# A change to a kernel

A Trainium2 kernel in raw Bass for eight cores. Each change is traced through the code before it is run; then its result is given, and at the end why.

## The inputs

From the reference program:

~~~python
kernel_name = 'mk_prb_d1_jaxref_1024_49d7ec'
~~~

The reference program's inputs, by name, type and shape, before any split over the cores:

~~~text
L0_attn_x: float32 [8, 2048, 1024]
L0_attn_norm_w: float32 [1024]
L0_attn_v_w: float32 [1024, 1024]
L0_attn_v_b: float32 [1024]
L0_attn_mx_w: float32 [3200, 1024]
L0_attn_mx_b: float32 [3200]
L0_attn_h_w: float32 [1024, 1024]
L0_attn_h_b: float32 [1024]
L0_attn_gamma: float32 [2, 128]
L0_attn_beta: float32 [2, 128]
L0_attn_alpha_rb: float32 [1, 128]
L0_attn_beta_rb: float32 [1, 128]
L0_attn_xproj_w: float32 [96, 1024]
L0_attn_dt_w: float32 [1024, 64]
L0_attn_dt_b: float32 [1024]
L0_attn_A_log: float32 [1024, 16]
L0_attn_D_p: float32 [1024]
L0_ffn_gate_w: float32 [1024, 64]
L0_ffn_shared_gate_w: float32 [1024, 1]
L0_ffn_shared_gate_up_w: float32 [1024, 4096]
L0_ffn_shared_down_w: float32 [2048, 1024]
L0_ffn_expert_gate_up_w: float32 [64, 1024, 1024]
L0_ffn_expert_down_w: float32 [64, 512, 1024]
~~~

## The kernel

This version passes the check below. Parts that the changes do not touch are left out, as marked.

~~~python
import numpy as np
import ml_dtypes
import concourse.bass as bass
import concourse.mybir as mybir
from concourse.bass import IndirectOffsetOnAxis
from concourse.bass_utils import run_bass_kernel_spmd
from contextlib import ExitStack
F32 = mybir.dt.float32
BF16 = mybir.dt.bfloat16
U32 = mybir.dt.uint32
AF = mybir.ActivationFunctionType
OP = mybir.AluOpType
AX = mybir.AxisListType
NCORES = 8
B, L, D = 8, 2048, 1024
# ... lines 16 to 18 left out
E = 64
CAP = 512
# ... lines 21 to 25 left out
NO = L // 128
DROP = 65536.0
def _host_arrays(inputs):
# ... lines 29 to 47 left out
    be = np.asarray(inputs["L0_attn_beta_rb"], f32).reshape(ZDIM)
# ... lines 49 to 54 left out
    a["sel"] = np.tile(np.eye(32, dtype=f32), (3, 1)).astype(ml_dtypes.bfloat16)
# ... lines 56 to 67 left out
    a["identity"] = np.eye(128, dtype=f32)
    a["identity_bf"] = np.eye(128, dtype=ml_dtypes.bfloat16)
    a["ones_f"] = np.ones((128, 128), f32)
# ... lines 71 to 77 stand in the diff
    ang = np.arange(L, dtype=np.float64)[:, None] * freqs[None, :]
    a["cos2"] = asc(np.concatenate([np.cos(ang).T, np.cos(ang).T], 0).astype(f32))
    a["sin2"] = asc(np.concatenate([-np.sin(ang).T, np.sin(ang).T], 0).astype(f32))
    return a
class Region:
    def __init__(self, tensor, start, words):
        self.t, self.off, self.end = tensor, start, start + words
    def raw(self, words):
        a = self.t[:, self.off:self.off + words]
        self.off += (words + 15) & ~15
        assert self.off <= self.end, (self.off, self.end)
        return a
    def f32(self, *shape):
        a = self.raw(int(np.prod(shape)))
        return a.rearrange("p (a c) -> p a c", a=shape[0]) if len(shape) == 2 else a
    def u32(self, *shape):
        return self.raw(int(np.prod(shape))).bitcast(U32)
    def bf(self, *shape):
        n = int(np.prod(shape))
        a = self.raw((n + 1) // 2).bitcast(BF16)[:, :n]
        return a.rearrange("p (a c) -> p a c", a=shape[0]) if len(shape) == 2 else a
def build_program():
# ... lines 100 to 103 left out
    def S(name):
        if name not in sem_table:
            sem_table[name] = spare.pop(0) if spare else stk.enter_context(nc.semaphore(name))
        return sem_table[name]
    din = {}
    def dram_in(name, shape, dt=F32):
        din[name] = nc.dram_tensor(name, list(shape), dt, kind="ExternalInput").ap()
        return din[name]
    x_own = dram_in("x_own", (L, D))
    for i in range(NCORES):
        dram_in(f"xr{i}", (1024, 2048))
    for nm, shp in [
# ... lines 116 to 121 left out
        ("gate_w", (128, 8 * E)), ("sg_w", (128, 8)), ("sgu_w", (16 * 128, 8 * 256)), ("sdown_w", (ISH, D)),
# ... lines 123 to 135 stand in the diff
    xn_own_d = dram_t("xn_own_d", (L, D), BF16)
    xn2T_d = dram_t("xn2T_d", (D, L))
    base_d = dram_t("base_d", (L, D))
    rT_d = dram_t("rT_d", (D, L))
    mxT_d = dram_t("mxT_d", (D, L), BF16)
    v_d = dram_t("v_d", (L, D), BF16)
    gtab_d = dram_t("gtab_d", (E * CAP, 1), U32)
    out_all = dram_t("out_all", (E * CAP, D), BF16)
    L_d = dram_t("L_d", (D, L))
    psum = stk.enter_context(nc.psum_tensor("psum", [128, 4096], F32))
    pb = [psum[:, i * 512:(i + 1) * 512] for i in range(8)]
    AR = 50688
    ar = stk.enter_context(nc.sbuf_tensor("ar", [128, AR], F32))
    def small(name, shape, dt=F32):
        return stk.enter_context(nc.sbuf_tensor(name, list(shape), dt))
    consts = []
# ... lines 152 to 155 left out
    c_ident = const("identity", (128, 128))
# ... lines 157 to 176 left out
    norm_w = const("norm_w", (128, 8))
# ... lines 178 to 180 left out
    s_rstd = s_rs[:, 0:NO]
    s_s2 = s_rs[:, NO:2 * NO]
    s_rp1 = s_rs[:, 2 * NO:3 * NO]
    s_nmr = small("s_nmr", (128, NO))
    s_qg = small("s_qg", (128, 1))
    s_qb = small("s_qb", (128, 1))
    s_gx = small("s_gx", (128, NO * 8), U32)
# ... lines 188 to 191 left out
    A = Region(ar, 0, AR - 1024)
    s_onesf = A.f32(128)
    s_onesb = c_onesb[:, :]
    s_tri = A.bf(128)
    s_before = A.bf(7, 128)
    s_gate = A.f32(8, E)
    s_gwc = A.bf(8, E)
    s_sgw = A.bf(8)
# ... lines 200 to 203 left out
    s_xnT = A.bf(8, L)
    at_x2T = A.off
    s_x2T = A.bf(8, L)
    at_xc = A.off
    s_xc = [A.f32(8, 512) for _ in range(2)]
    at_x2c = A.off
    s_x2c = A.f32(8, 512)
    at_vw = A.off
    s_vw = A.bf(8, D)
# ... lines 213 to 225 stand in the diff
    s_dg = [A.f32(128) for _ in range(6)]
    s_m8 = A.f32(8, 8)
    s_m8o = A.f32(NO, 8)
    s_ixo = A.u32(NO * 8)
# ... lines 230 to 232 left out
    s_masko = A.bf(NO, E)
    s_bse = A.f32(E)
    s_e512 = A.f32(E)
    s_pf = s_rep
    s_V = Region(ar, at_xnb, NO * E).f32(NO, E)
# ... lines 238 to 240 left out
    s_e8 = Region(ar, at_dg + 512, NO * 8).f32(NO, 8)
    s_ws = A.f32(NO)
    s_sg = A.f32(NO)
# ... lines 244 to 249 stand in the diff
    s_sdw = o.bf(16, D)
    o = Region(ar, at_x2c, 4096)
    s_wgu = [o.bf(8, 256) for _ in range(4)]
# ... lines 253 to 275 stand in the diff
    turn = {}
    for what, i in SEQ:
        if what in ("XP", "V", "UP", "DN"):
# ... lines 279 to 285 left out
    with nc.Block() as block:
# ... lines 287 to 289 left out
        def store_ln(s, i):
# ... lines 291 to 313 stand in the diff
            s.dma_start(out=s_before, in_=din["before"].rearrange("p (b c) -> p b c", b=7)).then_inc(S("const_in"), 16)
# ... lines 315 to 332 stand in the diff
                    if i >= 2:
                        s.wait_ge(S("pair_free"), turn["DN", i - 2] + 1)
                    s.dma_start(out=s_xb[i % 2], in_=x_own[i * 128:(i + 1) * 128, :]).then_inc(S(f"xb_in{i % 2}"), 16)
                    if i >= 1:
                        store_dn(s, i - 1)
            store_dn(s, NO - 1)
# ... lines 339 to 344 stand in the diff
        def _(g):
            g.dma_start(out=s_xt[0], in_=din["xr0"][0:128, :].rearrange("p (c t) -> p c t", c=8)).then_inc(S("xt_in0"), 16)
            g.dma_start(out=w_xp, in_=din["xproj_wT"].rearrange("(hc p) f -> p hc f", p=128)).then_inc(S("w_in"), 16)
# ... lines 348 to 357 stand in the diff
                if what == "R":
                    while loaded < min(64, 4 * i + 8):
                        if loaded >= 4:
                            g.wait_ge(S("r_pe"), loaded - 3)
                        b, q = divmod(loaded, 8)
# ... lines 363 to 374 stand in the diff
                elif what == "UP":
                    hf, f, sd = i
                    if hf == 0 and f == 0 and sd == 0:
                        g.wait_ge(S("v_pe"), NO)
                        g.wait_ge(S("xp_pe"), NXP)
                        g.dma_start(out=s_sdw, in_=din["sdown_w"].rearrange("(c p) d -> p c d", p=128)).then_inc(S("sdw_in"), 16)
                    u = 16 * hf + f + 3
                    if sd == 1 and 4 <= u < 32:
# ... lines 383 to 397 stand in the diff
            for h in range(8):
                mm = t.matmul(pb[6][:, 0:E], s_onesf, s_gate[:, h, :], start=(h == 0), stop=(h == 7))
            mm.then_inc(S("gm_pe"), 1)
            for what, i in SEQ:
# ... lines 402 to 425 stand in the diff
                        count_pe(t, i - 1)
                elif what == "XP":
                    n = turn[what, i]
# ... lines 429 to 436 stand in the diff
                    for h in range(8):
# ... lines 438 to 447 stand in the diff
                    t.wait_ge(S("xp_act"), i + 1)
                    for q in range(4):
                        n = turn[what, (i, q)]
                        free_pair(t, n)
                        for m in range(2):
                            mm = t.matmul(PAIR[n % 2][m][:, :], w_dt[0:64, 2 * q + m, :], s_dtin[0:64, i * 512:(i + 1) * 512],
                                          start=True, stop=True)
                        mm.then_inc(S("dt_pe"), 1)
# ... lines 456 to 467 left out
                elif what == "UP":
# ... lines 469 to 475 left out
                    for m in range(2):
                        for h in range(8):
                            mm = t.matmul(PAIR[n % 2][m][:, :], s_wgu[u % 4][:, h, m * 128:(m + 1) * 128], s_xnT[:, h, cols],
                                          start=(h == 0), stop=(h == 7))
                    mm.then_inc(S("up_pe"), 1)
                elif what == "DN":
# ... lines 482 to 486 left out
                    for d in range(2):
                        for f in range(16):
                            mm = t.matmul(PAIR[n % 2][d][:, :], s_act[:, f, (i % 8) * 128:(i % 8 + 1) * 128],
                                          s_sdw[:, f, d * 512:(d + 1) * 512], start=(f == 0), stop=(f == 15))
# ... lines 491 to 509 stand in the diff
                if what == "ST":
                    a.wait_ge(S("rr_dve"), i + 1)
                    c4 = slice(4 * i, 4 * i + 4)
                    a.activation(s_rs[:, 0:2 * NO].rearrange("p (a c) -> p a c", a=2)[:, :, c4], s_rr[:, :, c4], AF.Sqrt).then_inc(S("sq_act"), 1)
# ... lines 514 to 536 stand in the diff
                    a.wait_ge(S("xp_pe"), i + 1)
# ... lines 538 to 544 stand in the diff
                    for q in range(4):
# ... lines 546 to 549 left out
                        for m in range(2):
                            g8 = 2 * q + m
                            op = a.activation(s_xc[i % 2][:, g8, :], PAIR[n % 2][m][:, :], AF.Sigmoid, scale=-1.0,
                                              bias=s_ndtb[:, g8:g8 + 1])
# ... lines 554 to 571 left out
                elif what == "UP":
# ... lines 573 to 578 stand in the diff
                elif what == "DN":
                    a.wait_ge(S(f"xb_in{i % 2}"), 16 * (i // 2 + 1))
                    a.activation(s_xb[i % 2], s_xb[i % 2], AF.Identity, bias=s_nmr[:, i:i + 1],
                                 scale=s_rp1[:, i:i + 1]).then_inc(S("xb_act"), 1)
                elif what == "FW":
                    a.wait_ge(S("nb_dve"), 1)
                    for k in range(NO):
                        op = a.activation(s_e8[:, k, :], s_m8o[:, k, :], AF.Exp, bias=s_nb[:, k:k + 1],
                                          scale=s_rstd[:, k:k + 1], accum_out=s_ws[:, k:k + 1])
# ... lines 588 to 592 left out
        def _(v):
            chain = S("dve_chain")
            n = 0
            v.wait_ge(S("const_in"), 16 * NC)
            v.tensor_scalar(s_ndtb[:, :], dt_b[:, :], -1.0, None, OP.mult).then_inc(S("ndtb"), 1)
            v.tensor_scalar(s_qg[:, :], g0[:, :], sc128, None, OP.mult)
            v.tensor_scalar(s_qb[:, :], b0[:, :], sc128, None, OP.mult)
            v.tensor_scalar(s_e512, c_iota64[:, :], 512.0, None, OP.mult)
            v.wait_ge(S("gm_pe"), 1)
            v.scalar_tensor_tensor(s_gwc, pb[6][:, 0:E].unsqueeze(1).broadcast_to([128, 8, E]), -1.0 / D, s_gate,
                                   OP.mult, OP.add).then_inc(S("gwc"), 1)
# ... lines 604 to 612 stand in the diff
                        n += 1
                    v.wait_ge(chain, n)
                    c4 = slice(4 * i, 4 * i + 4)
                    mean = s_mv[:, c4, 0]
                    var = s_mv[:, c4, 1]
                    v.tensor_scalar(s_tmp[:, c4], var, EPS, None, OP.add).then_inc(chain, 1)
# ... lines 619 to 626 left out
                    v.tensor_scalar(s_tmp[:, c4], s_tmp[:, c4], EPS, None, OP.add).then_inc(chain, 1)
# ... lines 628 to 631 left out
                    v.tensor_scalar(s_rp1[:, c4], s_rstd[:, c4], 1.0, None, OP.add).then_inc(chain, 1)
# ... lines 633 to 656 stand in the diff
                    for j in range(8):
                        v.max(m8[:, j, :], pl[:, j * E:(j + 1) * E]).then_inc(chain, 1)
                    n += 8
                    v.wait_ge(chain, n)
                    for j in range(8):
                        v.match_replace(s_rep[:, j * E:(j + 1) * E], m8[:, j, :], pl[:, j * E:(j + 1) * E], -3e38).then_inc(chain, 1)
# ... lines 663 to 703 left out
                elif what == "DN":
# ... lines 705 to 707 left out
                    if i == 0:
                        v.wait_ge(S("sg_act"), 1)
                    if i >= 2:
                        v.wait_ge(S(f"bo_out{i % 2}"), 16 * (i // 2))
                    for d in range(2):
                        cols = slice(d * 512, (d + 1) * 512)
                        op = v.scalar_tensor_tensor(s_bo[i % 2][:, cols], PAIR[nn % 2][d][:, :], s_sg[:, i:i + 1],
# ... lines 715 to 744 stand in the diff
                        q = 8 * i + j
                        if j >= 2:
                            v.wait_ge(chain, n - 1)
                        v.scalar_tensor_tensor(s_sc[j % 2], c_iota64[:, :], s_ixf[:, q:q + 1], s_V[:, i, :],
                                               OP.is_equal, OP.mult, accum_out=s_slot[:, q:q + 1]).then_inc(chain, 1)
                        n += 1
                    v.wait_ge(chain, n)
                    v.tensor_copy(s_gx[:, 8 * i:8 * i + 8], s_slot[:, 8 * i:8 * i + 8]).then_inc(S("gx"), 1)
                elif what == "FW":
# ... lines 754 to 761 left out
                    v.scalar_tensor_tensor(s_w8[:, :], s_slot, DROP, s_e8.rearrange("p k j -> p (k j)"),
                                           OP.is_lt, OP.mult).then_inc(chain, 1)
                    n += 1
    A = Region(ar, 0, AR - 1024)
# ... lines 766 to 769 left out
    s_xB = A.f32(1024)
# ... lines 771 to 778 stand in the diff
    s_eact = [A.bf(4, 512) for _ in range(2)]
# ... lines 780 to 785 stand in the diff
    PB, PC = psum[:, 0:1024], psum[:, 1024:2048]
    PG, PU, PT, PO = pb[4], pb[5], pb[6], pb[7]
    def scan_step(r):
        ph, q = divmod(r, 64)
        nn, g = divmod(q, 4)
        gh, c2 = divmod(ph, 2)
        return ph, c2, nn, g, (4 * gh + g) * NST + nn
    with nc.Block() as block:
        def load_uL(s, ph):
            gh, c2 = divmod(ph, 2)
            cols = slice(c2 * 1024, (c2 + 1) * 1024)
# ... lines 797 to 904 left out
        def _(s):
            for sem in of_first:
                s.sem_clear(sem)
            for half in range(2):
                if half:
                    s.wait_ge(S("gt_pe"), half)
                s.dma_start(out=s_gtraw, in_=gtab_d[half * 16384:(half + 1) * 16384, :].rearrange(
                    "(g i) x -> g (i x)", g=128)).then_inc(S("gt_in"), 16)
# ... lines 913 to 918 stand in the diff
# ... lines 919 to 924 left out
            gather(g, last, 0)
            for ex in range(E):
                if ex + 1 < E:
                    gather(g, last, ex + 1)
# ... lines 929 to 934 stand in the diff
# ... lines 935 to 937 left out
                t.transpose(PT[:, 0:128], s_gtraw.bitcast(F32), c_ident[:, :]).then_inc(S("gt_pe"), 1)
# ... lines 939 to 1000 left out
        def _(v):
# ... lines 1002 to 1004 left out
            for r in range(NU):
# ... lines 1006 to 1032 left out
                v.tensor_tensor(s_hy, s_hh, PC, OP.mult).then_inc(S("scan_hy"), 1)
# ... lines 1034 to 1036 left out
                    v.wait_ge(S("scan_cry"), 64 * (ph // 2 + 1))
# ... lines 1038 to 1064 stand in the diff
    s_xh = [A.f32(512) for _ in range(2)]
# ... lines 1066 to 1069 left out
    s_snm = A.f32(NO)
# ... lines 1071 to 1089 stand in the diff
    PU, PH, PC, PT = pb[4], pb[5], pb[6], pb[7]
    NP1 = 36
    TBN = [0]
    for ib in range(NO):
        TBN.append(TBN[-1] + (2 if ib >= 8 else 1))
    ORDER = []
    for G in range(5):
# ... lines 1097 to 1105 left out
    with nc.Block() as block:
        def load_g(s, G):
            s.dma_start(out=s_mxT[0], in_=mxT_d.rearrange("(g p) t -> p g t", p=128)[
                :, :, G * 512:(G + 1) * 512]).then_inc(S("mxg_in"), 16)
        def store(s, q):
            i, d = divmod(q, 2)
            s.wait_ge(S("fin"), q + 1)
            s.dma_start(out=y_out[i * 128:(i + 1) * 128, d * 512:(d + 1) * 512], in_=s_o[q % 2]).then_inc(S(f"y_out{q % 2}"), 16)
# ... lines 1114 to 1121 stand in the diff
            s.dma_start(out=s_bs[1][0:1, :], in_=din["hb_row"][:, 512:1024]).then_inc(S("brow_in"), 16)
            for cc in range(4):
                if cc:
                    s.wait_ge(S("rot"), 4 * cc)
                s.dma_start(out=s_csn, in_=din["cos2"][:, cc * 512:(cc + 1) * 512]).then_inc(S("cs_in"), 16)
                s.dma_start(out=s_sn2, in_=din["sin2"][:, cc * 512:(cc + 1) * 512]).then_inc(S("cs_in"), 16)
# ... lines 1128 to 1134 left out
            for what, i in ORDER:
# ... lines 1136 to 1147 left out
                elif what == "UH":
                    if i == 0:
                        s.wait_ge(S("b3_in"), 48)
                    for d in range(2):
# ... lines 1152 to 1154 left out
                        cols = slice(d * 512, (d + 1) * 512)
# ... lines 1156 to 1164 left out
                s.wait_ge(S(f"y_out{p}"), 16 * 16)
# ... lines 1166 to 1173 stand in the diff
            last = g.to_reg(E * CAP - 1)
            g.wait_ge(S("p1_pe"), NP1)
            for q in range(3):
                g.memset(s_crow[q], 0.0).then_inc(S("crow_zero"), 1)
# ... lines 1178 to 1426 left out
        before = np.zeros((128, 7, 128), ml_dtypes.bfloat16)
# ... lines 1428 to 1434 left out
~~~

## The check

Each version is built for the chip and then run in the instruction-level simulator with its race detector on. The run must end, and the outputs must be finite and agree with the reference within bounds. A version can fail by a data race, a semaphore race, a deadlock, NaN or inf, wrong values, a read of memory that it has not written, or a refusal by the build. The simulator fills memory that was never written with NaN and refuses most reads of bytes that still belong to an earlier tile.

## Change 1, to the kernel above

~~~diff
--- before.py
+++ after.py
@@ -71,7 +71,8 @@
     a["ones_bf"] = np.ones((128, 128), ml_dtypes.bfloat16)
     a["tri_excl_bf"] = np.triu(np.ones((128, 128), f32), 1).astype(ml_dtypes.bfloat16)
     a["diagmask_bf"] = np.triu(np.full((128, 128), -1e30, f32), 1).astype(ml_dtypes.bfloat16)
-    a["tokid"] = (np.arange(NO)[None, :] * 128 + np.arange(128)[:, None]).astype(np.uint32)
+    a["iota_bf"] = np.broadcast_to(np.arange(32, dtype=f32), (128, 32)).astype(ml_dtypes.bfloat16)
+    a["row1"] = np.arange(1, 129, dtype=f32).reshape(128, 1)
     a["iota64_row"] = np.broadcast_to(np.arange(64, dtype=f32), (128, 64)).copy()
     half = ZDIM // 2
     freqs = np.exp(np.arange(half, dtype=np.float64) * (-np.log(10000.0) / half))
@@ -123,13 +124,12 @@
         ("egu_w", (E, D, 2 * IEXP)), ("edown_w", (E, IEXP, D)),
         ("identity", (128, 128)), ("ones_f", (128, 128)),
         ("iota64_row", (128, 64)), ("mxb_row", (1, MXF)), ("hb_row", (1, D)),
-        ("cos2", (128, L)), ("sin2", (128, L)), ("cpool", (128, 8)),
+        ("cos2", (128, L)), ("sin2", (128, L)), ("cpool", (128, 8)), ("row1", (128, 1)),
     ]:
         dram_in(nm, shp)
     for nm, shp in [("tri_excl_bf", (128, 128)), ("ones_bf", (128, 128)), ("identity_bf", (128, 128)), ("diagmask_bf", (128, 128)),
-                    ("before", (128, 7 * 128)), ("sel", (96, 32))]:
+                    ("before", (128, 7 * 128)), ("iota_bf", (128, 32)), ("sel", (96, 32))]:
         dram_in(nm, shp, BF16)
-    dram_in("tokid", (128, NO), U32)
     y_out = nc.dram_tensor("y", [L, D], F32, kind="ExternalOutput").ap()
     def dram_t(name, shape, dt=F32):
         return nc.dram_tensor(name, list(shape), dt).ap()
@@ -213,13 +213,14 @@
     s_xt = [A.bf(8, 256) for _ in range(4)]
     at_xn = A.off
     s_xn = [A.f32(D) for _ in range(3)]
-    s_xn += [Region(ar, at_vw + q * D, D).f32(D) for q in range(4)]
+    s_xn += [Region(ar, at_xc + q * D, D).f32(D) for q in range(8)]
+    NX = len(s_xn)
     at_xnb = A.off
     s_xnb = [A.bf(D) for _ in range(2)]
     s_bn = [A.f32(2, 6) for _ in range(2)]
     s_mv = A.f32(NO, 2)
-    s_tok = A.u32(NO)
-    s_none = A.u32(E * CAP // 128)
+    s_row1 = A.f32(1)
+    s_iotab = A.bf(32)
     s_rr = A.f32(2, NO)
     s_tmp = A.f32(NO)
     at_dg = A.off
@@ -244,6 +245,15 @@
     s_bcs = [A.f32(512) for _ in range(2)]
     s_vo = [a.bitcast(BF16) for a in s_bcs]
     s_s1 = [Region(ar, at_dg, 512).f32(512), s_gate.rearrange("p h e -> p (h e)")]
+    o = Region(ar, at_xn, 3072)
+    s_oh = []
+    for _ in range(2):
+        s_oh.append((o.bf(32, 16), o.bf(32, 32), o.bf(32, 32), o.bf(32, 16)))
+    s_tab = Region(ar, at_xn + 256, 1024).f32(1024)
+    o = Region(ar, at_xn, 2048)
+    s_rnd, s_hif = [o.f32(NO, E) for _ in range(2)]
+    s_hi = Region(ar, at_dg, 512).bf(NO, E)
+    s_lo = s_gate.rearrange("p h e -> p (h e)").bitcast(BF16).rearrange("p (k e) -> p k e", k=NO)
     o = Region(ar, at_xc, 8192)
     s_act = o.bf(16, 1024)
     o = Region(ar, at_x2T, 8192)
@@ -253,23 +263,23 @@
     o = Region(ar, at_vw, 4096)
     s_xb = [o.f32(D) for _ in range(2)]
     s_bo = [o.f32(D) for _ in range(2)]
-    late = [(s_onesf, "ones_f"), (s_tri, "tri_excl_bf"), (s_tok, "tokid")]
+    late = [(s_onesf, "ones_f"), (s_tri, "tri_excl_bf"), (s_row1, "row1"), (s_iotab, "iota_bf")]
     NC = len(consts) + len(late) + 2
     SEQ = []
     SEQ += [("ST", 0), ("ST", 1), ("LN", 0), ("R", 0), ("ST", 2), ("LN", 1), ("R", 1), ("ST", 3), ("LN", 2), ("LN", 3)]
-    SEQ += [("XP", tc) for tc in range(4)] + [("G", 0)]
+    SEQ += [("P", 0)] + [("XP", tc) for tc in range(4)] + [("G", 0)]
     main = []
     for tc in range(4):
         main += [("DT", tc)] + [("V", 4 * tc + i) for i in range(4)]
     for hf in range(2):
         main += [("UP", (hf, f, s)) for f in range(16) for s in range(2)]
         main += [("DN", 8 * hf + k) for k in range(8)]
-    side = [("R", g) for g in range(2, 16)] + [("FB", 0)] + [("F", k) for k in range(NO)] + [("FW", 0)]
-    due = [3 * (g + 1) for g in range(14)] + [44] + [46 + k for k in range(NO)] + [64]
+    side = [(3 * (g + 1), ("R", g + 2)) for g in range(14)] + [(44, ("FB", 0))] + [(46 + k, ("F", k)) for k in range(NO)]
+    side += [(1 + n // 2, ("T", divmod(n, NO))) for n in range(2 * NO)] + [(64, ("FW", 0))]
+    side.sort(key=lambda d: d[0])
     for i, m in enumerate(main):
-        while side and due[0] <= i:
-            SEQ.append(side.pop(0))
-            due.pop(0)
+        while side and side[0][0] <= i:
+            SEQ.append(side.pop(0)[1])
         SEQ.append(m)
     assert not side
     PAIR = [(pb[1], pb[2]), (pb[3], pb[4])]
@@ -291,23 +301,23 @@
             cols = slice(i * 512, (i + 1) * 512)
             s.wait_ge(S("x2_dve"), 8 * (i + 1))
             s.dma_start(out=xn2T_d.rearrange("(h p) t -> p h t", p=128)[:, :, cols], in_=s_x2c).then_inc(S("x2_out"), 16)
-            if i < 2:
-                s.wait_ge(S("xnT_act"), i + 1)
-                for h in range(2):
-                    s.dma_start(out=s_xc[i][:, :, h * 256:(h + 1) * 256],
-                                in_=din["xr0"][(2 * (i + 2) + h) * 128:(2 * (i + 2) + h + 1) * 128, :].rearrange(
-                                    "p (c t) -> p c t", c=8)).then_inc(S(f"xc_in{i}"), 16)
+        def load_x(s, i):
+            for k in range(4 * i, 4 * i + 4):
+                if k >= NX:
+                    s.wait_ge(S("ln_pe"), 8 * ((k - NX) // 4 + 1))
+                s.dma_start(out=s_xn[k % NX], in_=x_own[k * 128:(k + 1) * 128, :]).then_inc(S(f"x_in{k % 2}"), 16)
         def store_dn(s, k):
             s.wait_ge(S("pair_free"), turn["DN", k] + 1)
             s.dma_start(out=base_d[k * 128:(k + 1) * 128, :], in_=s_bo[k % 2]).then_inc(S(f"bo_out{k % 2}"), 16)
         def count_pe(t, i):
             t.wait_ge(S("r_mask"), i + 1)
             if i == 2:
-                t.wait_ge(S("x2_dve"), 32)
+                t.wait_ge(S("sg_act"), 1)
             t.matmul(pb[0][:, :], s_before[:, i // 2 - 1, :], s_mask[i % 2], start=(i == 2), stop=(i == 15)).then_inc(S("cnt_pe"), 1)
         @block.sync
         def _(s):
-            for tt, src in consts:
+            load_x(s, 0)
+            for tt, src in consts[0::2]:
                 s.dma_start(out=tt[:, :], in_=src).then_inc(S("const_in"), 16)
             for tt, nm in late:
                 s.dma_start(out=tt, in_=din[nm]).then_inc(S("const_in"), 16)
@@ -315,18 +325,17 @@
             s.dma_start(out=s_gate, in_=din["gate_w"].rearrange("p (h e) -> p h e", h=8)).then_inc(S("const_in"), 16)
             for what, i in SEQ:
                 if what == "ST":
-                    for k in range(4 * i, 4 * i + 4):
-                        if k >= 7:
-                            s.wait_ge(S("xn_act"), k - 6)
-                        s.dma_start(out=s_xn[k % 7], in_=x_own[k * 128:(k + 1) * 128, :]).then_inc(S(f"x_in{k % 7}"), 16)
-                    if i == 0:
-                        for q in range(2):
-                            for h in range(2):
-                                s.dma_start(out=s_xc[q][:, :, h * 256:(h + 1) * 256],
-                                            in_=din["xr0"][(2 * q + h) * 128:(2 * q + h + 1) * 128, :].rearrange(
-                                                "p (c t) -> p c t", c=8)).then_inc(S(f"xc_in{q}"), 16)
+                    if i:
+                        load_x(s, i)
                 elif what == "LN":
                     store_ln(s, i)
+                elif what == "T" and i[1] == NO - 1:
+                    h = i[0]
+                    s.wait_ge(S("tab_dve"), h + 1)
+                    for e in range(8):
+                        s.dma_start(out=gtab_d.rearrange("(g e p i) x -> e p g (i x)", g=8, e=8, p=16)[e][:, 4 * h:4 * h + 4, :],
+                                    in_=s_tab.bitcast(U32).rearrange("p (g c) -> p g c", g=4)[
+                                        e * 16:(e + 1) * 16, :, e * 32:(e + 1) * 32]).then_inc(S("tab_out"), 16)
                 elif what == "DN":
                     if i == 0:
                         s.wait_ge(S("v_pe"), NO)
@@ -339,6 +348,7 @@
             for p in range(2):
                 s.wait_ge(S(f"bo_out{p}"), 16 * 8)
             s.wait_ge(S("x2_out"), 16 * 4)
+            s.wait_ge(S("tab_out"), 16 * 16)
             for p in range(2):
                 s.wait_ge(S(f"xno_out{p}"), 16 * 8)
         @block.gpsimd
@@ -348,10 +358,6 @@
             g.dma_start(out=w_dt[0:64], in_=din["dt_wT"].rearrange("r (c f) -> r c f", c=8)).then_inc(S("w_in"), 16)
             g.dma_start(out=s_sgw, in_=din["sg_w"]).then_inc(S("w_in"), 16)
             g.dma_start(out=w_vb[0:1], in_=din["v_b"]).then_inc(S("w_in"), 16)
-            last = g.to_reg(E * CAP - 1)
-            g.memset(s_none, L).then_inc(S("none_set"), 1)
-            g.wait_ge(S("none_set"), 1)
-            g.dma_start(out=gtab_d.rearrange("(p i) x -> p (i x)", p=128), in_=s_none).then_inc(S("none_out"), 16)
             g.wait_ge(S("const_in"), 16 * NC)
             loaded = 1
             for n, (what, i) in enumerate(SEQ):
@@ -363,12 +369,14 @@
                         g.dma_start(out=s_xt[loaded % 4], in_=din[f"xr{b}"][q * 128:(q + 1) * 128, :].rearrange(
                             "p (c t) -> p c t", c=8)).then_inc(S(f"xt_in{loaded % 4}"), 16)
                         loaded += 1
-                elif what == "LN" and i == 3:
-                    g.wait_ge(S("xn_act"), NO)
-                    g.dma_start(out=s_vw, in_=din["v_wT"].rearrange("(c p) d -> p c d", p=128)).then_inc(S("vw_in"), 16)
+                elif what == "LN":
+                    g.wait_ge(S("x2_dve"), 8 * (i + 1))
+                    g.tensor_copy(s_x2T[:, :, i * 512:(i + 1) * 512], s_x2c).then_inc(S("x2T_set"), 1)
+                    if i == 0:
+                        g.dma_start(out=s_vw, in_=din["v_wT"].rearrange("(c p) d -> p c d", p=128)).then_inc(S("vw_in"), 16)
                 elif what == "DT" and i == 0:
                     g.wait_ge(S("x2_out"), 16 * 4)
-                    g.wait_ge(S("x2_act"), 4)
+                    g.wait_ge(S("x2T_set"), 4)
                     for u in range(4):
                         g.dma_start(out=s_wgu[u], in_=din["sgu_w"][u * 128:(u + 1) * 128, :].rearrange(
                             "p (c f) -> p c f", c=8)).then_inc(S(f"wgu_in{u}"), 16)
@@ -383,15 +391,6 @@
                         g.wait_ge(S("up_pe"), 2 * (u - 3))
                         g.dma_start(out=s_wgu[u % 4], in_=din["sgu_w"][(u % 16) * 128:(u % 16 + 1) * 128, :].rearrange(
                             "p (c f) -> p c f", c=8)).then_inc(S(f"wgu_in{u % 4}"), 16)
-                elif what == "F":
-                    g.wait_ge(S("gx"), i + 1)
-                    if i == 0:
-                        g.wait_ge(S("none_out"), 16)
-                    for j in range(8):
-                        g.indirect_dma_start(gtab_d, IndirectOffsetOnAxis(s_gx[:, 8 * i + j:8 * i + j + 1], 0),
-                                             s_tok[:, i:i + 1], None, bounds_check=last,
-                                             oob_is_err=False).then_inc(S("gtab_out"), 16)
-            g.wait_ge(S("gtab_out"), 128 * NO)
         @block.tensor
         def _(t):
             t.wait_ge(S("const_in"), 16 * NC)
@@ -402,24 +401,35 @@
                 if what == "ST":
                     if i >= 2:
                         t.wait_ge(S("x2_dve"), 8 * (i - 1))
-                    for k in range(4):
-                        for m in range(3):
-                            n = 12 * i + 3 * k + m
-                            t.wait_ge(S("dg_act"), n + 1)
-                            t.matmul(pb[3 * (i % 2) + m][:, k * 128:(k + 1) * 128], s_onesf, s_dg[n % 6],
-                                     start=True, stop=True).then_inc(S("bc_pe"), 1)
+                    for k in range(4 * i, 4 * i + 4):
+                        t.wait_ge(S("dg_act"), k + 1)
+                        t.matmul(pb[5 * (i % 2)][:, (k % 4) * 128:(k % 4 + 1) * 128], s_onesf, s_dg[k % 6],
+                                 start=True, stop=True).then_inc(S("bc_pe"), 1)
+                elif what == "LN":
+                    t.wait_ge(S("xn_act"), 4 * (i + 1))
+                    for h in range(8):
+                        n = 8 * i + h
+                        if n >= 4:
+                            t.wait_ge(S("xnT_act"), n - 3)
+                            t.wait_ge(S("x2_dve"), n - 3)
+                        for k in range(4):
+                            mm = t.transpose(pb[1 + n % 4][:, k * 128:(k + 1) * 128],
+                                             s_xn[(4 * i + k) % NX][:, h * 128:(h + 1) * 128], c_ident[:, :])
+                        mm.then_inc(S("ln_pe"), 1)
                 elif what == "R":
                     if i < 2:
                         t.wait_ge(S("gwc"), 1)
                     else:
-                        t.wait_ge(S("r_mask"), i - 1)
+                        t.wait_ge(S("r_mask"), i)
+                    if i == 1:
+                        t.wait_ge(S("r_mask"), 1)
                     for q in range(4):
                         c = 4 * i + q
                         t.wait_ge(S(f"xt_in{c % 4}"), 16 * (c // 4 + 1))
                         for sub in range(2):
                             j = 2 * q + sub
                             for h in range(8):
-                                mm = t.matmul(pb[6 + i % 2][:, j * E:(j + 1) * E], s_xt[c % 4][:, h, sub * 128:(sub + 1) * 128],
+                                mm = t.matmul(pb[7][:, j * E:(j + 1) * E], s_xt[c % 4][:, h, sub * 128:(sub + 1) * 128],
                                               s_gwc[:, h, :], start=(h == 0), stop=(h == 7))
                         mm.then_inc(S("r_pe"), 1)
                     if i >= 3:
@@ -429,8 +439,9 @@
                     if i == 0:
                         t.wait_ge(S("w_in"), 16 * 4)
                         t.wait_ge(S("x2_dve"), 32)
+                        t.wait_ge(S("xnT_act"), 32)
                     free_pair(t, n)
-                    t.wait_ge(S("x2_act"), i + 1)
+                    t.wait_ge(S("x2T_set"), i + 1)
                     a, b = PAIR[n % 2]
                     for h in range(8):
                         t.matmul(a[0:64, :], w_xp[:, h, 0:64], s_x2T[:, h, i * 512:(i + 1) * 512], start=(h == 0), stop=(h == 7))
@@ -438,10 +449,11 @@
                         mm = t.matmul(b[0:96, :], w_xp[:, h, 64:160], s_x2T[:, h, i * 512:(i + 1) * 512], start=(h == 0), stop=(h == 7))
                     mm.then_inc(S("xp_pe"), 1)
                 elif what == "G":
-                    t.wait_ge(S("xnT_act"), 4)
+                    t.wait_ge(S("xnT_act"), 32)
+                    t.wait_ge(S("x2_dve"), 32)
                     for k in range(NO):
                         for h in range(8):
-                            mm = t.matmul(pb[5][:, k:k + 1], s_xnT[:, h, k * 128:(k + 1) * 128], s_sgw[:, h:h + 1],
+                            mm = t.matmul(pb[0][:, k:k + 1], s_xnT[:, h, k * 128:(k + 1) * 128], s_sgw[:, h:h + 1],
                                           start=(h == 0), stop=(h == 7))
                     mm.then_inc(S("g_pe"), 1)
                 elif what == "DT":
@@ -491,19 +503,40 @@
                     mm.then_inc(S("dn_pe"), 1)
                 elif what == "FB":
                     count_pe(t, 15)
+                elif what == "P":
+                    t.wait_ge(S("r_mask"), 2)
+                    t.wait_ge(S("x2_dve"), 32)
                     for k in range(NO):
-                        if k == 0:
-                            t.wait_ge(S("sg_act"), 1)
-                        if k == 8:
-                            t.wait_ge(S("base_dve"), 1)
-                        out = pb[5 if k < 8 else 0][:, (k % 8) * E:(k % 8 + 1) * E]
+                        out = pb[5 + k // 8][:, (k % 8) * E:(k % 8 + 1) * E]
                         mm = t.matmul(out, s_tri, s_masko[:, k, :], start=True, stop=(k == 0))
                         for j in range(k):
                             mm = t.matmul(out, s_onesb, s_masko[:, j, :], start=False, stop=(j == k - 1))
                         if k % 8 == 7:
                             mm.then_inc(S("pos_pe"), 1)
+                elif what == "T":
+                    h, k = i
+                    n = NO * h + k
+                    hi, lo, lov, hik = s_oh[n % 2]
+                    t.wait_ge(S("oh_dve"), n + 1)
+                    if h and k == 0:
+                        t.wait_ge(S("tab_dve"), h)
+                    if k == 0:
+                        for b in range(2):
+                            t.matmul(pb[5 + b], hi[:, 0:8, :].rearrange("p e c -> p (e c)"), hik.rearrange("p e c -> p (e c)"),
+                                     start=True, stop=False)
+                    for g in range(4):
+                        out = psum[:, 2560 + g * 256:2560 + (g + 1) * 256]
+                        e8 = slice(8 * g, 8 * g + 8)
+                        mm = t.matmul(out, hi[:, e8, :].rearrange("p e c -> p (e c)"), lov[:, e8, :].rearrange("p e c -> p (e c)"),
+                                      start=False, stop=False)
+                        if k:
+                            mm = t.matmul(out, hik[:, e8, :].rearrange("p e c -> p (e c)"),
+                                          lo[:, e8, :].rearrange("p e c -> p (e c)"), start=False, stop=(k == NO - 1 and g % 2 == 1))
+                    mm.then_inc(S("tab_pe"), 1)
         @block.scalar
         def _(a):
+            for tt, src in consts[1::2]:
+                a.dma_start(out=tt[:, :], in_=src).then_inc(S("const_in"), 16)
             a.wait_ge(S("const_in"), 16 * NC)
             a.activation(s_expA[:, :], A_log[:, :], AF.Exp)
             for what, i in SEQ:
@@ -514,23 +547,23 @@
                     a.wait_ge(S("stat"), i + 1)
                     for k in range(4):
                         kt = 4 * i + k
-                        for m, st in enumerate((s_rstd, s_nmr, s_s2)):
-                            n = 3 * kt + m
-                            if n >= 6:
-                                a.wait_ge(S("bc_pe"), n - 5)
-                            a.activation(s_dg[n % 6], c_ident[:, :], AF.Identity, scale=st[:, kt:kt + 1]).then_inc(S("dg_act"), 1)
+                        if kt >= 6:
+                            a.wait_ge(S("bc_pe"), kt - 5)
+                        a.activation(s_dg[kt % 6], c_ident[:, :], AF.Identity, scale=s_s2[:, kt:kt + 1]).then_inc(S("dg_act"), 1)
                         if kt >= 2:
                             a.wait_ge(S(f"xno_out{kt % 2}"), 16 * (kt // 2))
-                        a.activation(s_xnb[kt % 2], s_xn[kt % 7], AF.Identity, bias=s_nmr[:, kt:kt + 1],
+                        a.activation(s_xnb[kt % 2], s_xn[kt % NX], AF.Identity, bias=s_nmr[:, kt:kt + 1],
+                                     scale=s_rstd[:, kt:kt + 1]).then_inc(S("xnb_act"), 1)
+                        a.wait_ge(S("xnb_act"), kt + 1)
+                        a.activation(s_xn[kt % NX], s_xn[kt % NX], AF.Identity, bias=s_nmr[:, kt:kt + 1],
                                      scale=s_rstd[:, kt:kt + 1]).then_inc(S("xn_act"), 1)
-                        a.wait_ge(S("xn_act"), kt + 1)
                         a.dma_start(out=xn_own_d[kt * 128:(kt + 1) * 128, :], in_=s_xnb[kt % 2]).then_inc(S(f"xno_out{kt % 2}"), 16)
                 elif what == "LN":
                     cols = slice(i * 512, (i + 1) * 512)
-                    a.wait_ge(S("xnT_dve"), i + 1)
-                    a.copy(s_xnT[:, :, cols], s_xc[i % 2]).then_inc(S("xnT_act"), 1)
-                    a.wait_ge(S("x2_dve"), 8 * (i + 1))
-                    a.copy(s_x2T[:, :, cols], s_x2c).then_inc(S("x2_act"), 1)
+                    for h in range(8):
+                        n = 8 * i + h
+                        a.wait_ge(S("ln_pe"), n + 1)
+                        a.copy(s_xnT[:, h, cols], pb[1 + n % 4][:, :]).then_inc(S("xnT_act"), 1)
                 elif what == "XP":
                     n = turn[what, i]
                     pa = PAIR[n % 2][0]
@@ -538,7 +571,7 @@
                     a.copy(s_dtin[0:64, i * 512:(i + 1) * 512], pa[0:64, :]).then_inc(S("xp_act"), 1)
                 elif what == "G":
                     a.wait_ge(S("g_pe"), 1)
-                    a.activation(s_sg, pb[5][:, 0:NO], AF.Sigmoid).then_inc(S("sg_act"), 1)
+                    a.activation(s_sg, pb[0][:, 0:NO], AF.Sigmoid).then_inc(S("sg_act"), 1)
                 elif what == "DT":
                     if i == 0:
                         a.wait_ge(S("pair_free"), NXP)
@@ -573,6 +606,8 @@
                     n = turn[what, i]
                     u = UPN[i]
                     a.wait_ge(S("up_pe"), u + 1)
+                    if u == 0:
+                        a.wait_ge(S("tab_pe"), 2 * NO)
                     if u >= 2:
                         a.wait_ge(S("pair_free"), turn["UP", UPS[u - 2]] + 1)
                     a.activation(s_s1[u % 2], PAIR[n % 2][0][:, :], AF.Silu).then_inc(S("up_act"), 1)
@@ -604,9 +639,9 @@
             for what, i in SEQ:
                 if what == "ST":
                     for k in range(4 * i, 4 * i + 4):
-                        v.wait_ge(S(f"x_in{k % 7}"), 16 * (k // 7 + 1))
+                        v.wait_ge(S(f"x_in{k % 2}"), 16 * (k // 2 + 1))
                         for m in range(2):
-                            v.bn_stats(s_bn[k % 2][:, m, :], s_xn[k % 7][:, m * 512:(m + 1) * 512]).then_inc(chain, 1)
+                            v.bn_stats(s_bn[k % 2][:, m, :], s_xn[k % NX][:, m * 512:(m + 1) * 512]).then_inc(chain, 1)
                         n += 2
                         v.wait_ge(chain, n)
                         v.bn_aggr(s_mv[:, k, :], s_bn[k % 2]).then_inc(chain, 1)
@@ -633,24 +668,17 @@
                     n += 1
                     v.scalar_tensor_tensor(s_nmr[:, c4], mean, -1.0, s_rstd[:, c4], OP.mult, OP.mult).then_inc(S("stat"), 1)
                 elif what == "LN":
-                    x = s_xc[i % 2]
-                    v.wait_ge(S(f"xc_in{i % 2}"), 32 * (i // 2 + 1))
-                    v.wait_ge(S("bc_pe"), 12 * (i + 1))
-                    bk = 3 * (i % 2)
-                    wide = [pb[bk + m][:, :].unsqueeze(1).broadcast_to([128, 8, 512]) for m in range(2)]
-                    v.tensor_tensor(x, x, wide[0], OP.mult).then_inc(chain, 1)
-                    n += 1
-                    v.wait_ge(chain, n)
-                    v.tensor_tensor(x, x, wide[1], OP.add).then_inc(S("xnT_dve"), 1)
-                    v.wait_ge(S("xnT_dve"), i + 1)
+                    v.wait_ge(S("bc_pe"), 4 * (i + 1))
                     if i:
                         v.wait_ge(S("x2_out"), 16 * i)
-                        v.wait_ge(S("x2_act"), i)
+                        v.wait_ge(S("x2T_set"), i)
                     for h in range(8):
-                        v.scalar_tensor_tensor(s_x2c[:, h, :], x[:, h, :], norm_w[:, h:h + 1], pb[bk + 2][:, :],
+                        n8 = 8 * i + h
+                        v.wait_ge(S("ln_pe"), n8 + 1)
+                        v.scalar_tensor_tensor(s_x2c[:, h, :], pb[1 + n8 % 4][:, :], norm_w[:, h:h + 1], pb[5 * (i % 2)][:, :],
                                                OP.mult, OP.mult).then_inc(S("x2_dve"), 1)
                 elif what == "R":
-                    pl = pb[6 + i % 2]
+                    pl = pb[7]
                     m8 = s_m8 if i >= 2 else s_m8o[:, 8 * i:8 * i + 8, :]
                     mask = s_mask[i % 2] if i >= 2 else s_masko[:, 8 * i:8 * i + 8, :]
                     v.wait_ge(S("r_pe"), 4 * (i + 1))
@@ -715,30 +743,80 @@
                                                     s_xb[i % 2][:, cols], OP.mult, OP.add)
                     op.then_inc(S("pair_free"), 1)
                 elif what == "FB":
-                    for p in range(2):
-                        v.wait_ge(S(f"xno_out{p}"), 16 * 8)
                     v.wait_ge(S("cnt_pe"), 14)
                     v.reduce_sum(s_bse, pb[0][:, :].rearrange("p (j e) -> p e j", j=8), AX.X).then_inc(S("base_dve"), 1)
                     v.tensor_copy(s_ixf, s_ixo).then_inc(chain, 1)
                     n += 1
                     v.wait_ge(S("base_dve"), 1)
                     for b in range(2):
-                        pos = pb[5 if b == 0 else 0][:, :].rearrange("p (j e) -> p j e", j=8)
                         pf = s_pf.rearrange("p (j e) -> p j e", j=8)
                         V = s_V[:, 8 * b:8 * b + 8, :]
-                        v.wait_ge(S("pos_pe"), b + 1)
                         v.wait_ge(chain, n)
-                        v.tensor_tensor(pf, pos, s_bse.unsqueeze(1).broadcast_to([128, 8, E]), OP.add).then_inc(chain, 1)
+                        v.tensor_tensor(pf, V, s_bse.unsqueeze(1).broadcast_to([128, 8, E]), OP.add).then_inc(chain, 1)
                         n += 1
                         v.wait_ge(chain, n)
                         v.tensor_scalar(pf, pf, float(CAP), DROP, OP.is_ge, OP.mult).then_inc(chain, 1)
                         n += 1
                         v.wait_ge(chain, n)
-                        v.tensor_tensor(pf, pf, pos, OP.add).then_inc(chain, 1)
+                        v.tensor_tensor(V, pf, V, OP.add).then_inc(chain, 1)
                         n += 1
                         v.wait_ge(chain, n)
-                        v.tensor_tensor(V, pf, s_e512.unsqueeze(1).broadcast_to([128, 8, E]), OP.add).then_inc(chain, 1)
+                        v.tensor_tensor(V, V, s_e512.unsqueeze(1).broadcast_to([128, 8, E]), OP.add).then_inc(chain, 1)
                         n += 1
+                elif what == "P":
+                    for p in range(2):
+                        v.wait_ge(S(f"xno_out{p}"), 16 * 8)
+                    for b in range(2):
+                        v.wait_ge(S("pos_pe"), b + 1)
+                        v.tensor_copy(s_V[:, 8 * b:8 * b + 8, :], pb[5 + b].rearrange("p (j e) -> p j e", j=8)).then_inc(chain, 1)
+                    n += 2
+                    v.wait_ge(S("xn_act"), NO)
+                    v.wait_ge(chain, n)
+                    v.tensor_scalar(s_rnd, s_V, -15.5, 1.0 / 32.0, OP.add, OP.mult).then_inc(chain, 1)
+                    n += 1
+                    v.wait_ge(chain, n)
+                    v.tensor_scalar(s_rnd, s_rnd, 12582912.0, None, OP.add).then_inc(chain, 1)
+                    n += 1
+                    v.wait_ge(chain, n)
+                    v.tensor_scalar(s_hif, s_rnd, -12582912.0, None, OP.add).then_inc(chain, 1)
+                    n += 1
+                    v.wait_ge(chain, n)
+                    v.scalar_tensor_tensor(s_lo, s_hif, -32.0, s_V, OP.mult, OP.add).then_inc(chain, 1)
+                    v.tensor_scalar(s_rnd, s_masko, -100.0, 100.0, OP.mult, OP.add).then_inc(chain, 1)
+                    n += 2
+                    v.wait_ge(chain, n)
+                    v.tensor_tensor(s_hi, s_hif, s_rnd, OP.add).then_inc(chain, 1)
+                    n += 1
+                    v.wait_ge(chain, n)
+                elif what == "T":
+                    h, k = i
+                    q = NO * h + k
+                    hi, lo, lov, hik = s_oh[q % 2]
+                    e32 = slice(32 * h, 32 * h + 32)
+                    if q >= 2:
+                        v.wait_ge(S("tab_pe"), q - 1)
+                    if h and k == 0:
+                        v.wait_ge(S("tab_out"), 16 * 8)
+                    v.tensor_tensor(hi, s_hi[:, k, e32].unsqueeze(2).broadcast_to([128, 32, 16]),
+                                    s_iotab[:, 0:16].unsqueeze(1).broadcast_to([128, 32, 16]), OP.is_equal).then_inc(chain, 1)
+                    v.tensor_tensor(lo, s_lo[:, k, e32].unsqueeze(2).broadcast_to([128, 32, 32]),
+                                    s_iotab[:, 0:32].unsqueeze(1).broadcast_to([128, 32, 32]), OP.is_equal).then_inc(chain, 1)
+                    n += 2
+                    v.wait_ge(chain, n)
+                    v.tensor_scalar(hik, hi, 128.0 * k, None, OP.mult).then_inc(chain, 1)
+                    n += 1
+                    v.wait_ge(chain, n)
+                    v.tensor_scalar(lov, lo, s_row1[:, 0:1], None, OP.mult).then_inc(S("oh_dve"), 1)
+                    if k == NO - 1:
+                        tb = psum[:, 2560:3584]
+                        v.wait_ge(S("tab_pe"), q + 1)
+                        v.tensor_scalar(s_tab, tb, 0.0, float(L + 1), OP.is_equal, OP.mult).then_inc(chain, 1)
+                        n += 1
+                        v.wait_ge(chain, n)
+                        v.scalar_tensor_tensor(s_tab, tb, -1.0, s_tab, OP.add, OP.add).then_inc(chain, 1)
+                        n += 1
+                        v.wait_ge(chain, n)
+                        v.tensor_copy(s_tab.bitcast(U32), s_tab).then_inc(S("tab_dve"), 1)
                 elif what == "F":
                     v.wait_ge(chain, n)
                     for j in range(8):
@@ -771,8 +849,10 @@
     s_hh = A.f32(1024)
     s_hy = A.f32(1024)
     s_mxo = A.bf(1024)
+    at_wg = A.off
     s_wg = [A.bf(8, 1024) for _ in range(3)]
     s_wd = [A.bf(4, 1024) for _ in range(2)]
+    at_braw = A.off
     s_braw = [A.bf(4, 1024) for _ in range(2)]
     s_bufT = [A.bf(8, 512) for _ in range(2)]
     s_es1 = [A.f32(512) for _ in range(2)]
@@ -780,6 +860,9 @@
     s_eout = [A.bf(1024) for _ in range(3)]
     s_gtraw = A.u32(128)
     s_gtT = A.u32(256)
+    w_r = Region(ar, at_wg + 4096, 4096).bf(8, 1024)
+    w_z = Region(ar, at_wg + 8192, 512).bf(8, 128)
+    s_mxT = [Region(ar, at_braw, 2048).bf(8, 512), Region(ar, at_wg + 8704, 2048).bf(8, 512)]
     NU = 4 * E
     of_first = [sem for name, sem in sem_table.items()
                 if name.rstrip("0123") not in ("xt_in", "w_in", "vw_in", "wgu_in", "sdw_in", "gtab_out", "none_out")]
@@ -913,6 +996,14 @@
             load_uL(s, 0)
             for ph in range(1, 4):
                 load_uL(s, ph)
+            mxv = mxT_d.rearrange("(g p) t -> p g t", p=128)
+            s.wait_ge(S("mx_out"), 16 * 12)
+            for tc in range(2):
+                if tc == 0:
+                    s.wait_ge(S("et_pe"), 4 * (E - 1))
+                else:
+                    s.wait_ge(S("eg_pe"), 8 * (E - 1))
+                s.dma_start(out=s_mxT[tc], in_=mxv[:, :, tc * 512:(tc + 1) * 512]).then_inc(S(f"mxT_in{tc}"), 16)
         @block.gpsimd
         def _(g):
             last = g.to_reg(L - 1)
@@ -929,6 +1020,10 @@
                 if 2 <= ex + 1 < E:
                     load_wg(g, ex + 1)
                 load_wd(g, ex)
+            mw = din["mx_wT"].rearrange("(c p) f -> p c f", p=128)
+            g.wait_ge(S("eg_pe"), 8 * (E - 1))
+            g.dma_start(out=w_z, in_=mw[:, :, D:D + 128]).then_inc(S("wz_in"), 16)
+            g.dma_start(out=w_r, in_=mw[:, :, D + 128:2 * D + 128]).then_inc(S("wr_in"), 16)
         @block.tensor
         def _(t):
             for half in range(2):
@@ -1038,27 +1133,27 @@
                 v.wait_ge(S("scan_hy"), r + 1)
                 v.tensor_tensor(s_ya[:, g, :], s_ya[:, g, :], s_hy, OP.add).then_inc(S("scan_ya"), 1)
             gated(v, NU - 1)
-    A = Region(ar, 0, AR)
+    A = Region(ar, 0, at_wg + 4096)
     w_u = A.bf(8, 1024)
     w_hx = A.bf(8, 1024)
     w_h = A.bf(8, 1024)
-    s_mxT = [A.bf(8, 512)]
     s_vv = A.bf(16, 1024)
     s_qT = A.bf(L)
     s_kT = A.bf(L)
     s_aT = A.bf(L)
-    s_bT = A.bf(L)
-    s_rp = [A.f32(512) for _ in range(3)]
-    s_b3 = A.bf(2 * D)
+    s_crow = [Region(ar, at_wg + 4096 + 2048 * q, 2048).bf(4, 1024) for q in range(3)]
+    A = Region(ar, at_wg + 10752, at_braw - at_wg - 10752)
     at_at = A.off
     s_at = A.bf(16, 512)
+    s_rp = [A.f32(512) for _ in range(3)]
+    A = Region(ar, at_braw + 2048, AR - at_braw - 2048)
+    s_bT = A.bf(L)
+    s_b3 = A.bf(2 * D)
     at_p32 = A.off
     s_p32 = A.f32(L)
     s_pbf = A.bf(L)
     at_hro = A.off
     s_hro = A.bf(8, 512)
-    at_crow = A.off
-    s_crow = [A.bf(4, 1024) for _ in range(3)]
     s_wdg = A.bf(8, 128)
     s_bs = [A.f32(512) for _ in range(2)]
     at_xh = A.off
@@ -1071,19 +1166,15 @@
     s_sum = A.f32(NO)
     s_rsm = A.f32(NO)
     o = Region(ar, at_at, 4096)
-    s_mxT.append(o.bf(8, 512))
     s_rst = [o.f32(512) for _ in range(3)]
     s_z1 = o.f32(512)
     o = Region(ar, at_p32, 2048)
     s_csn = o.f32(512)
     s_sn2 = o.f32(512)
     s_t1b = o.f32(512)
-    o = Region(ar, at_crow, 6144)
-    w_z = o.bf(8, 128)
-    w_r = o.bf(8, 1024)
     s_brow = Region(ar, at_hro, 2 * D).f32(2 * D)
     s_bhi = Region(ar, at_xh, 3 * D).bf(3, 2 * D)
-    for name in ["wz_in", "wr_in", "wu_in", "crow_in0", "crow_in1", "crow_in2"]:
+    for name in ["wu_in", "crow_in0", "crow_in1", "crow_in2"]:
         S(name)
     spare += of_first
     SB = psum[:, 0:2048]
@@ -1114,8 +1205,6 @@
         @block.sync
         def _(s):
             mxv = mxT_d.rearrange("(g p) t -> p g t", p=128)
-            for tc in range(2):
-                s.dma_start(out=s_mxT[tc], in_=mxv[:, :, tc * 512:(tc + 1) * 512]).then_inc(S(f"mxT_in{tc}"), 16)
             s.dma_start(out=s_brow[0:1, 0:D], in_=din["mxb_row"][:, 0:D]).then_inc(S("brow_in"), 16)
             s.dma_start(out=s_brow[0:1, D:2 * D], in_=din["mxb_row"][:, 2 * D + 128:3 * D + 128]).then_inc(S("brow_in"), 16)
             s.dma_start(out=s_bs[0][0:1, :], in_=din["hb_row"][:, 0:512]).then_inc(S("brow_in"), 16)
@@ -1166,8 +1255,6 @@
         @block.gpsimd
         def _(g):
             mw = din["mx_wT"].rearrange("(c p) f -> p c f", p=128)
-            g.dma_start(out=w_z, in_=mw[:, :, D:D + 128]).then_inc(S("wz_in"), 16)
-            g.dma_start(out=w_r, in_=mw[:, :, D + 128:2 * D + 128]).then_inc(S("wr_in"), 16)
             g.dma_start(out=w_u, in_=mw[:, :, 0:D]).then_inc(S("wu_in"), 16)
             g.dma_start(out=w_hx, in_=mw[:, :, 2 * D + 128:3 * D + 128]).then_inc(S("wu_in"), 16)
             g.dma_start(out=w_h, in_=din["h_wT"].rearrange("(c p) d -> p c d", p=128)).then_inc(S("wu_in"), 16)
~~~

### Trace

1. Hunks in order.
- Host arrays: `tokid` goes; `iota_bf`, `row1` come.
- `s_xn` grows from 7 to 11 slots (3 own, 8 in `at_xc`); `s_tok` and `s_none` go.
- New aliases: `s_oh`, `s_tab`, `s_rnd`, `s_hif`, `s_hi`, `s_lo`.
- SEQ gains `P` and 32 `T` items.
- Sync: `load_x` replaces the slot-wise loads, with semaphore `x_in{k % 2}`; `tab_out` stores are new; half of the constants move to the scalar queue.
- gpsimd: the table fill and scatter go; a copy into `s_x2T` comes.
- PE: transposes into pb[1..4], one broadcast in pb[0] or pb[5], `R` in pb[7] only, `P` in pb[5], pb[6], `T` in pb[5], pb[6].
- ACT and DVE follow. The second block preloads `w_r`, `w_z`, `s_mxT`; the third block is laid out anew.

2. Slots of `s_xn`. `if k >= NX: s.wait_ge(S("ln_pe"), 8 * ((k - NX) // 4 + 1))`. For k=11 (slot 0, last held k=0) the wait is 8, the end of LN 0, which read k=0..3. For k=14 (slot 3, held k=3) it is 8. For k=15 (slot 4, held k=4) it is 16, the end of LN 1. PE waits `xn_act` before each LN, so ACT's reads are also done. Slot reuse closes.

3. Semaphores of those loads. `s.dma_start(out=s_xn[k % NX], ...).then_inc(S(f"x_in{k % 2}"), 16)`. By hand: `load_x(s, 0)` issues k=0,1,2,3 with no wait between, so x_in0 gets k=0 and k=2, x_in1 gets k=1 and k=3. ST 1 adds k=4..7, again without a wait, since k < 11. Before any consumer is needed, x_in0 can have k=0,2,4,6 in flight.
The reader: `v.wait_ge(S(f"x_in{k % 2}"), 16 * (k // 2 + 1))`. For k=0 this is x_in0 >= 16. Is 16 only reachable by k=0? The Trainium skill, DMA: Bandwidth & Descriptors, says a transfer's engines finish independently, each posting its +1, and that two DMAs in flight on one semaphore can satisfy the earlier wait with the later's increments; one semaphore is due per in-flight slot. So x_in0 = 16 may be, for example, 15 from k=0 and 1 from k=2, with rows of tile 0 still missing.

4. Does something else order it? All are on the sync queue, but the same page says completion is not FIFO per issuing engine. DVE also waits `const_in` for 16*NC first; that counts other DMAs, some of them from the scalar queue and the rest queued behind k=0 to k=3 on the sync queue. `ln_pe` waits start only at k=11. In the old text `x_in{k % 7}` had seven semaphores for seven slots, and `xn_act` held back the next use of each, so a single DMA was in flight per semaphore. The protection left with that hunk. A middle trip: k=4 waits x_in0 >= 48 while k=6 (and k=8, after ST 2 is issued) may be counting into it. Last trip: k=14 waits x_in0 >= 128, the full total, and is sound. The finding stands for trips such as k=4: the wait can be met by different increments, and bn_stats then reads bytes that are not ordered with their load.

5. LN banks. PE writes pb[1 + n%4], then both `a.copy(s_xnT[:, h, cols], pb[1 + n % 4][:, :])` and DVE's `scalar_tensor_tensor(... pb[1 + n8 % 4] ...)` wait only for ln_pe n+1. Does anything keep the two readers apart? No: each waits for PE alone. The Trainium skill's PSUM page says ScalarE read against VectorE read on one bank and quadrant also raises a collision. PE's own rewrite is ordered: `xnT_act` and `x2_dve` both n-3 for n >= 4, so n=4 waits for reader 0 in both. The unordered pair is read against read; a detector of conflicting accesses may or may not count it. It stays a second, weaker finding.

6. R in pb[7]. PE waits `r_mask` 1 for i=1 and `r_mask` i for i>=2, so the previous group's masks are done. It closes. gpsimd in R 0 loads to 8 tiles, waiting r_pe up to 4, which PE reaches in R 0 itself; no cycle there.

7. P. Banks 5 and 6: x2_dve 32 ends the last read of pb[5] as broadcast, and `gwc` ended that of pb[6]. DVE copies both into `s_V`, at `at_xnb`, after `xno_out` 128 on both. `s_rnd` over `at_xn` follows ln_pe 32, waited in DVE's own LN 3. Rounding: V=31 gives 15.5/32=0.484, to 0; V=32 gives 0.516, to 1; low parts lie in 0..31. Closed.

8. T. Each `s_oh` entry takes 256+512+512+256 = 1536 words; two take 3072, the size of the three own slots. `s_tab` spans 256..1280, inside entry 0. At q=15 entry 1 is in use and `tab_pe` 16 ends all reads; q=16 writes entry 0 only after `tab_out` 128, which is all eight stores of the first half. The waits use the full total, so these shared stores are sound.
PSUM: the first matmul per bank has start=True over 512 columns with `hik` equal to hi*0, thus zeros, and all four g ranges then accumulate. Values: row 1..128 and 128k up to 1920 are exact in bf16. An empty entry becomes 2049-1 = 2048 = L. `h=1` restarts after `tab_dve` 1. Closed.

9. Aliases freed later. `s_lo` lies on `s_gate`, `s_hi` on `at_dg`; `s_s1` covers both, and ACT's first UP waits `tab_pe` 32. Local positions without base are tabled, while FB still marks dropped slots in V for the weight test. The values agree.

10. Second block. `s_mxT[0]` lies on `s_braw` slot 0 and waits et_pe 4*(E-1); `w_r` is wg slot 1, `w_z` and `s_mxT[1]` slot 2; expert 63 uses 63%3=0, slot 0. The increments of `et_pe` and `eg_pe` are in lines left out, so the counts cannot be confirmed. Since the faulty loads come at the kernel's start, this place is met much later.

11. Weighing. The x_in sharing is present from the first instructions: two to several DMAs count into one semaphore, and an intermediate threshold is awaited. It is certain from the code in its structure, on any schedule, and a checker of semaphores would see it at the wait for k=4. The read-against-read bank overlap in LN comes later and is less sure to be refused. Forecast: the version fails first by a semaphore race on `x_in0` or `x_in1`.

Verdict before the run: it fails with a semaphore race (chance of passing: 22 in 100).

### Result

The version was refused by the build.

~~~text
AssertionError: scalar_tensor_tensor: in0 and in1 cannot both be in PSUM; an instruction reads at most one non-scalar input from PSUM (copy one to SBUF first)
  line 1506, in kernel: _CACHE["nc"] = build_program()
  line 627, in build_program: @block.vector
  line 678, in _: v.scalar_tensor_tensor(s_x2c[:, h, :], pb[1 + n8 % 4][:, :], norm_w[:, h:h + 1], pb[5 * (i % 2)][:, :],
~~~

## Trying a fix

The message points at line 678, in the DVE branch for `LN`: `scalar_tensor_tensor` takes in0 from `pb[1 + n8 % 4]`, the transposed tile, and in1 from `pb[5 * (i % 2)]`, the broadcast. Both are PSUM banks; one is allowed. The change set this off by replacing the SBUF operand `x[:, h, :]` with the transpose bank. One operand has to be in SBUF. The broadcast serves all eight `h`, so one float32 copy per group suffices. `s_bcs[0]` has its 512 words, and its other uses likely begin at `XP`. Two faults of the trace are mended as well: step 3's shared `x_in` semaphores, where tiles 0 and 2 are in flight on one, and step 5's unordered ACT and DVE reads of one bank.

~~~diff
--- before.py
+++ after.py
@@ -306,5 +306,5 @@
                 if k >= NX:
                     s.wait_ge(S("ln_pe"), 8 * ((k - NX) // 4 + 1))
-                s.dma_start(out=s_xn[k % NX], in_=x_own[k * 128:(k + 1) * 128, :]).then_inc(S(f"x_in{k % 2}"), 16)
+                s.dma_start(out=s_xn[k % NX], in_=x_own[k * 128:(k + 1) * 128, :]).then_inc(S(f"x_in{k % 8}"), 16)
         def store_dn(s, k):
             s.wait_ge(S("pair_free"), turn["DN", k] + 1)
@@ -564,4 +564,5 @@
                         n = 8 * i + h
                         a.wait_ge(S("ln_pe"), n + 1)
+                        a.wait_ge(S("x2_dve"), n + 1)
                         a.copy(s_xnT[:, h, cols], pb[1 + n % 4][:, :]).then_inc(S("xnT_act"), 1)
                 elif what == "XP":
@@ -640,5 +641,5 @@
                 if what == "ST":
                     for k in range(4 * i, 4 * i + 4):
-                        v.wait_ge(S(f"x_in{k % 2}"), 16 * (k // 2 + 1))
+                        v.wait_ge(S(f"x_in{k % 8}"), 16 * (k // 8 + 1))
                         for m in range(2):
                             v.bn_stats(s_bn[k % 2][:, m, :], s_xn[k % NX][:, m * 512:(m + 1) * 512]).then_inc(chain, 1)
@@ -673,8 +674,12 @@
                         v.wait_ge(S("x2_out"), 16 * i)
                         v.wait_ge(S("x2T_set"), i)
+                        v.wait_ge(S("x2_dve"), 8 * i)
+                    v.tensor_copy(s_bcs[0], pb[5 * (i % 2)][:, :]).then_inc(chain, 1)
+                    n += 1
+                    v.wait_ge(chain, n)
                     for h in range(8):
                         n8 = 8 * i + h
                         v.wait_ge(S("ln_pe"), n8 + 1)
-                        v.scalar_tensor_tensor(s_x2c[:, h, :], pb[1 + n8 % 4][:, :], norm_w[:, h:h + 1], pb[5 * (i % 2)][:, :],
+                        v.scalar_tensor_tensor(s_x2c[:, h, :], pb[1 + n8 % 4][:, :], norm_w[:, h:h + 1], s_bcs[0],
                                                OP.mult, OP.mult).then_inc(S("x2_dve"), 1)
                 elif what == "R":
~~~

One PSUM operand remains, and `chain` orders the copy before its readers. `XP` follows `x2_dve` 32, so reuse of `s_bcs` is ordered. With eight `x_in` semaphores, tile 8 is issued after `store_ln` 0 has waited `x2_dve` 8, by which time DVE has passed the waits for tiles 0 to 7. ACT's wait closes no cycle, since DVE's `LN` needs nothing from it. Risks are the semaphore total, an unseen early use of `s_bcs`, and the preloads of the second block, whose counts are in left-out lines. Chance of passing: 58 in 100.

The patched version passed the check.

The build refusal is gone, and the patched version passed the whole check, though it was not run on a chip. The patch cures the fault, keeping the transposes. No run tested the `x_in` and ACT waits alone. The added `x2_dve` wait in DVE repeats what `x2_out` gives. ACT and DVE lose their overlap on one bank. The forecast's "DVE's `LN` needs nothing from it" is false: from n = 4, `ln_pe` needs `xnT_act` n - 3, so the chain runs backwards without a cycle. That `s_bcs` is free before `XP` was guessed from left-out lines.

## Why change 1 failed

The Trainium skill's PSUM page states the rule that decides the case: a VectorE instruction may take at most one tensor input from PSUM, and a per-partition scalar such as `norm_w` does not count. Before the change the first input came from `s_xc` in SBUF, so only the broadcast was in PSUM.

On a chip. The build refuses this version, so no program exists and nothing reaches a chip.

The trace in hindsight. Step 5 went wrong. It took up "DVE's `scalar_tensor_tensor(... pb[1 + n8 % 4] ...)`" and checked only the ordering of that bank's readers. It cut the call before its fourth operand and never asked whether the operands were legal together. The diff prints both, and the rule decides it before any run.

Steps 3 and 4 named the shared `x_in{k % 2}` semaphores. The build stopped first, so no run shows that race. The patched version counts in `x_in{k % 8}`, which leaves one load in flight per semaphore. The two unordered readers of step 5 are gone too: ACT now waits `x2_dve` n + 1, after DVE's read. Step 11 called the semaphore race first, though a build refusal precedes any wait.

Step 3's counts hold. Step 4's middle trip is right that k=6 may count into `x_in0` while k=4 is awaited, but wrong about k=8: the sync queue issues ST 2 only after `store_ln(s, 0)` has waited for `x2_dve` 8, which DVE reaches in LN 0, after its waits of ST 1.

To carry over. When a change moves a VectorE instruction's tensor input from SBUF to PSUM, list the memory of every non-scalar input of that instruction before studying its waits: at most one may be in PSUM, the inputs of `max_index` and `match_replace` aside.
